# A change to a kernel

A Trainium2 kernel in raw Bass. Each change is traced through the code before it is run; then its result is given, and at the end why.

## The inputs

From the reference program:

~~~python
kernel_name = 'mk_adj_preln_d4_adj_r2_9d6167'
~~~

The reference program's inputs, by name, type and shape:

~~~text
x: float32 [4096, 128]
adj: float32 [4096, 4096]
L0_gnn_t: float32 [1]
L0_gnn_alpha: float32 [1]
L0_gnn_W: float32 [128, 128]
L0_gnn_b: float32 [128]
L1_gnn_ff0_w: float32 [2, 128, 128]
L1_gnn_ff1_w: float32 [2, 128, 128]
L1_gnn_attn_w: float32 [2, 256]
L1_gnn_g1: float32 [128]
L1_gnn_b1: float32 [128]
L1_gnn_g2: float32 [128]
L1_gnn_b2: float32 [128]
L2_gnn_cmt_weight: float32 [4096]
L2_gnn_W: float32 [128, 128]
L2_gnn_a: float32 [256]
~~~

## The kernel

This version passes the check below. Parts that the changes do not touch are left out, as marked.

~~~python
from contextlib import ExitStack
import concourse.bass as bass
from concourse import mybir
P = 128
ALU = mybir.AluOpType
ACT = mybir.ActivationFunctionType
F32 = mybir.dt.float32
U8 = mybir.dt.uint8
AX_X = mybir.AxisListType.X
EPS = 1e-5
class Steps:
    def __init__(self, eng, sem):
        self.eng, self.sem, self.done, self.extra = eng, sem, 0, None
    def mark(self, ins):
        ins.then_inc(self.sem, 1)
        self.done += 1
    def wait(self):
        self.eng.wait_ge(self.sem, self.done if self.extra is None else self.extra + self.done)
    def then(self, ins):
        self.mark(ins)
        self.wait()
    def enter(self, turn, per_turn):
        self.start, self.per_turn, self.extra = self.done, per_turn, turn * per_turn
    def leave(self, turns):
        assert self.done - self.start == self.per_turn, (self.done - self.start, self.per_turn)
        self.done, self.extra = self.start + self.per_turn * turns, None
def graph_layers(nc, x, adj, adj_t, diag, alpha, w0_t, bias0, ff0, ff0_t, ff1_t, attn, g1, b1, g2, b2,
                 w2, w2_t, a2, out, inputs1):
    N, D = x.shape
    T = N // P
    Q = 4
    S = T // Q
    QC = S * P
    DW = D + 1
    PW = D + 4
    HEADS = 2
    BANK = 512
    NB = (S + 2) // 3
    STREAM = 4
    DEEP = 8
    EB = 3
    WEIGHTS = 15
    with ExitStack() as ctx:
        def sb(name, shape, dt=F32):
            return ctx.enter_context(nc.sbuf_tensor(name, shape, dt))
        def sem(name):
            return ctx.enter_context(nc.semaphore(name))
        mask = sb("mask", [P, T * N], U8)
        X = sb("X", [P, T, D])
        G = sb("G", [P, 2, T, DW])
        ring = sb("ring", [P, 5, QC])
        U = sb("U", [P, S * DW])
        V = sb("V", [P, S, D])
# ... lines 54 to 67 left out
        inv = sb("inv", [P, S])
        zero = sb("zero", [P, S])
        dsub = sb("dsub", [P, T])
        R = ring[:, 0, :]
        E = [ring[:, 1 + i, :] for i in range(EB)]
# ... lines 73 to 95 left out
        acc = ctx.enter_context(nc.psum_tensor("acc", [P, NB, BANK], F32))
        turn = ctx.enter_context(nc.psum_tensor("turn", [P, 2 * BANK], F32))
        mix = ctx.enter_context(nc.psum_tensor("mix", [P, NB, BANK], F32))
# ... lines 99 to 101 left out
        SLOPE = {1: 0.01, 2: 0.01, 3: 0.2}
        rank = {1: score1[:, :, 0], 2: score1[:, :, 1], 3: score2[:, :, 0]}
        row = {1: score1[:, :, 2], 2: score1[:, :, 3], 3: score2[:, :, 1]}
        EARLY = T - S
        early_top = {1: 1, 3: 4}
        late_top = {1: 2, 2: 3, 3: 5}
        kept_rows = {1: 2, 2: 6, 3: 11}
# ... lines 109 to 137 left out
        block = ctx.enter_context(nc.Block())
        def fixed(v):
            return isinstance(v, int)
        def span(t, start, n):
            return t[:, start:start + n] if fixed(start) else t[:, bass.ds(start, n)]
        def blocks(t, q, n=S, at=0):
            return span(t, q * S + at, n)
        def width(b):
            return min(3, S - 3 * b)
        def quarters(eng, first, last, body, steps=None, per_turn=0):
            with eng.Fori(first, last + 1) as q:
                if steps:
                    steps.enter(q - first if first else q, per_turn)
                body(q)
            if steps:
                steps.leave(last + 1 - first)
        def wait(eng, signal, count):
            if not fixed(count) or count > 0:
                eng.wait_ge(signal, count)
        @block.sync
        def _(sp):
            def load_x(q):
                sp.dma_start(X[:, q * S:(q + 1) * S, :],
                             x[q * QC:(q + 1) * QC, :].rearrange("(s p) d -> p s d", p=P)).then_inc(x_loaded[q], 16)
            def stream(src, slots, loaded, used, h, q, some=range(T)):
                L = len(loaded)
# ... lines 164 to 172 left out
            def layer0(q, some=range(T)):
                stream(adj_t, lambda s: ring[:, s, :], slot_loaded, slot_used, 0, q, some)
            def layer3(q):
                stream(adj, lambda s: stream3[:, s, :], deep_loaded, deep_used, 4, q)
# ... lines 177 to 210 left out
        def _(pool):
            nc.gpsimd.memset(ident[:, :], 0.0).then_inc(ident_zero, 1)
            pool.wait_ge(ident_zero, 1)
            nc.gpsimd.affine_select(out=ident[:, :], in_=ident[:, :], compare_op=ALU.not_equal, fill=1.0,
                                    base=0, pattern=[[-1, P]], channel_multiplier=1).then_inc(consts_made, 1)
        @block.tensor
        def _(pe):
            def products(n, k, lhs, g, done, fix):
                for s in range(S):
# ... lines 220 to 222 left out
                    if k == 0 and s % 3 == 0:
                        wait(pe, acc_taken, n * NB - NB + b + 1 if not (fixed(n) and n == 0) else 0)
                    mm = pe.matmul(acc[:, b, (s % 3) * DW:(s % 3) * DW + DW], lhs[:, s * P:(s + 1) * P], g,
                                   start=(k == 0 and s % 3 == 0), stop=(k == T - 1), skip_group_check=True)
# ... lines 227 to 232 left out
            def spread(col, dst):
                return pe.transpose(dst, col.broadcast_to([P, P]), ident[:, :])
            def turn_v():
                for s in range(S):
                    mm = pe.transpose(turn[:, s * P:(s + 1) * P], V[:, s, :], ident[:, :])
                return mm
            def feed(p, weights, wide, spreads, posts):
                def turned():
                    pe.wait_ge(f_norm, p + 1)
                    wait(pe, rows_kept, spreads)
                    turn_v().then_inc(f_turned, 1)
                def project():
                    pe.wait_ge(f_wide, p + 1)
                    if fixed(p) and p == 2 * Q:
                        pe.wait_ge(bias_made, late_top[2])
                    wait(pe, f_placed, p)
                    wait(pe, post_done, posts)
                    for s in range(S):
                        mm = pe.matmul(mix[:, s // 3, (s % 3) * PW:(s % 3) * PW + wide],
                                       U[:, s * P:(s + 1) * P], weights, start=True, stop=True,
                                       skip_group_check=True)
                    mm.then_inc(f_projected, 1)
                return turned, project
            def post1(j, spreads, feeds):
                def turned():
                    pe.wait_ge(n_norm, j + 1)
                    pe.wait_ge(rows_kept, spreads)
                    turn_v().then_inc(n_turned, 1)
                def apply(h):
                    pe.wait_ge(n_wide, j + 1)
                    pe.wait_ge(f_placed, feeds)
                    for s in range(S):
                        mm = pe.matmul(mixed[:, s * P:(s + 1) * P], U[:, s * P:(s + 1) * P], ff1T[:, h, :],
                                       start=True, stop=True, skip_group_check=True)
                    mm.then_inc(ff_done, 1)
                return turned, apply
            def spread_top(i):
                pe.wait_ge(top_placed, i)
                spread(top, one).then_inc(top_spread, 1)
            def spread_rows(m, feeds=0):
                wait(pe, f_wide, feeds)
                pe.wait_ge(rq_ready, m + 1)
                wait(pe, rows_kept, m)
                for s in range(S):
                    mm = spread(rq[:, s:s + 1], turn[:, s * P:(s + 1) * P])
                mm.then_inc(rows_spread, 1)
            def run(h, q, hooks):
                n = q + h * Q
                for k in range(T):
                    if h == 0:
                        pe.wait_ge(slot_loaded[k % STREAM], (q * (T // STREAM) + k // STREAM + 1) * 16)
                        pe.wait_ge(mask_made, q * T + k + 1)
                        if fixed(q) and q == 0 and k % S == 0:
                            pe.wait_ge(f_placed, k // S + 1)
                        lhs, used = ring[:, k % STREAM, :], slot_used
                    elif h == 4:
                        pe.wait_ge(deep_loaded[k % DEEP], (q * (T // DEEP) + k // DEEP + 1) * 16)
                        if fixed(q) and q == 0 and k % S == 0:
                            pe.wait_ge(f_norm, 4 * Q + k // S + 1)
                        lhs, used = stream3[:, k % DEEP, :], deep_used
                    else:
                        pe.wait_ge(e_made, (n - Q) * T + k + 1)
                        if fixed(q) and q == 0 and k % S == 0:
                            pe.wait_ge(g_scaled[k // S], h)
                        lhs, used = E[k % EB], e_used
                        if k == 0 and h != 2 and not (fixed(q) and q == 0):
                            pe.wait_ge(fixed_v, fixes[h])
                    products(n, k, lhs, G[:, h % 2, k, :], used, fixes[h] if h in fixes and fixed(q) and q == 0 else 0)
                    if k in hooks:
                        hooks[k]()
            pe.wait_ge(consts_made, 1)
            pe.wait_ge(w0_loaded, 16)
            own = [feed(p, w0T, D, 0, 0) for p in range(Q)]
            own[0][0]()
            own[0][1]()
            def scores_behind_projections():
                pe.wait_ge(weights_loaded, 16 * WEIGHTS)
                pe.wait_ge(f_placed, Q)
                for h, raw in enumerate(ff0raw + [w2raw]):
                    mm = pe.matmul(one[:, 2 * h:2 * h + 2], raw, attnc[:, 2 * h:2 * h + 2], start=True, stop=True,
                                   skip_group_check=True)
                mm.then_inc(qv_summed, 1)
            run(0, 0, {2: own[1][0], 4: own[1][1], 9: own[2][0], 12: own[2][1], 17: own[3][0], 20: own[3][1],
                       28: scores_behind_projections})
            def stage0(q, more={}):
                turned, project = feed(Q + q - 1, proj1, PW, 0, q)
                run(0, q, {19: turned, 22: project} | more)
            pe.wait_ge(qv_placed, 1)
            quarters(pe, 1, Q - 2, stage0)
            stage0(Q - 1, {25: lambda: spread_top(early_top[1]), 28: lambda: spread_rows(0)})
            def stage1(q):
                m = q + kept_rows[1]
                first = fixed(q) and q == 0
                turned, project = feed(q + 2 * Q, ff0T1, D, m, q + Q)
                if first:
                    own = feed(2 * Q - 1, proj1, PW, 1, Q)
                    hooks = {16: own[0], 18: own[1], 20: lambda: spread_top(late_top[1]), 22: lambda: spread_rows(1),
                             25: lambda: spread_top(late_top[2]), 27: turned, 29: lambda: spread_rows(m, 2 * Q + 1), 30: project}
                else:
                    rows_turned, apply = post1(q - 1, m, q + 2 * Q)
                    hooks = {10: rows_turned, 12: lambda: apply(0), 23: turned, 26: project, 27: lambda: spread_rows(m, q + 2 * Q + 1)}
                run(1, q, hooks)
            stage1(0)
            quarters(pe, 1, Q - 1, stage1)
            def stage2(q):
                m = q + kept_rows[2]
                first = fixed(q) and q == 0
                rows_turned, apply = post1(q - 1 + Q, m, 3 * Q if first else q - 1 + 3 * Q)
                hooks = {10: rows_turned, 12: lambda: apply(0 if first else 1)}
                if not first:
                    turned, project = feed(q - 1 + 3 * Q, proj2, D + 2, m, q + 2 * Q)
                    hooks.update({23: turned, 25 if fixed(q) else 29: project})
                if fixed(q) and q == Q - 1:
                    hooks[28] = lambda: spread_top(early_top[3])
                    hooks[30] = lambda: spread_rows(m)
                else:
                    hooks[27] = lambda: spread_rows(m, 0 if first else q + 3 * Q)
                run(2, q, hooks)
            stage2(0)
            pe.wait_ge(qv2_placed, 1)
            quarters(pe, 1, Q - 2, stage2)
            stage2(Q - 1)
            def spread_mean():
                pe.wait_ge(mean_ready, 1)
                pe.wait_ge(f_placed, 4 * Q)
                pe.matmul(mixed[:, 0:D], hmean.broadcast_to([P, P]), proj2[:, 0:D], start=True, stop=True)\
                    .then_inc(mean_spread, 1)
            rows_turned, apply = post1(2 * Q - 1, kept_rows[3] - 1, 4 * Q - 1)
            turned, project = feed(4 * Q - 1, proj2, D + 2, kept_rows[3] - 1, 3 * Q)
            run(3, 0, {9: rows_turned, 11: lambda: apply(1), 19: turned, 21: project,
                       22: lambda: spread_top(late_top[3]), 23: lambda: spread_rows(kept_rows[3] - 1), 26: spread_mean,
                       28: lambda: spread_rows(kept_rows[3])})
            def stage3(q):
                run(3, q, {28: lambda: spread_rows(q + kept_rows[3])})
            quarters(pe, 1, Q - 2, stage3)
            run(3, Q - 1, {})
            run(4, 0, {})
            quarters(pe, 1, Q - 1, lambda q: run(4, q, {}))
        @block.scalar
        def _(act):
            def settle():
                act.copy(seen, ident[:, 0:1])
            def ready(func):
                act.activation(warm[func], ident[:, 0:1], func)
            def normalise(dst, src, mul, add, func, done):
                for s in range(S):
                    ins = act.activation(dst(s), src(s), func, bias=add(s), scale=mul(s))
                if done is not None:
                    ins.then_inc(done, 1)
            def local(t):
                return lambda s: t[:, s:s + 1]
            def of_v(s):
                return V[:, s, :]
            def deviation(got, n, done):
                act.wait_ge(got, n)
                act.activation(dev[:, :], var[:, :], ACT.Sqrt).then_inc(done, 1)
            def widen(got, n, done, scale_=None, bias_=None, halves=None):
                act.wait_ge(got, n)
                for c in range(2):
                    src, dst = turn[:, c * BANK:(c + 1) * BANK], U[:, c * BANK:(c + 1) * BANK]
                    if halves is not None:
                        ins = act.activation(dst, src, ACT.Identity, accum_out=hpart[c])
                    elif scale_ is not None:
                        ins = act.activation(dst, src, ACT.Identity, bias=bias_, scale=scale_)
                    else:
                        ins = act.copy(dst, src)
                ins.then_inc(done, 1)
            def feed(h, p, q, between=()):
                def of_x(s):
                    return blocks(X, q, 1, s)[:, 0, :]
                if h == 2:
                    act.wait_ge(rows_kept, 1)
                    def known(i):
                        return lambda s: blocks(norms[:, i, :], q, 1, s)
                    settle()
                    normalise(of_v, of_x, known(0), known(1), ACT.Relu, f2_in)
                    act.wait_ge(f2_in, q + Q + 1)
                    normalise(of_v, of_v, known(2), known(3), ACT.Identity, f_norm)
                else:
                    deviation(f_var, p - Q + 1 if h > 2 else p + 1, f_dev)
                    act.wait_ge(f_scale, p - Q + 1 if h > 2 else p + 1)
                    settle()
                    if h == 4:
                        normalise(lambda s: blocks(G[:, 0, :, :], q, 1, s)[:, 0, 0:D], of_x, local(scale), local(shift),
                                  ACT.Relu, f_norm)
                        return
                    normalise(of_v, of_x, local(scale), local(shift), ACT.Relu, f2_in if h == 1 else f_norm)
                    if h == 1:
                        deviation(f2_var, q + 1, f2_dev)
                        act.wait_ge(f2_scale, q + 1)
                        normalise(of_v, of_v, local(scale), local(shift), ACT.Identity, f_norm)
                if h in (1, 2):
                    widen(f_turned, p + 1, f_wide, g1c, b1c)
                elif h == 3:
                    wait(act, half_summed, 0 if fixed(q) and q == 0 else q * 1)
                    widen(f_turned, p + 1, f_wide, halves=True)
                else:
                    widen(f_turned, p + 1, f_wide)
                for step in between:
                    step()
                act.wait_ge(f_projected, p + 1)
                for b in range(NB):
                    c = width(b)
                    got = mix[:, b, 0:c * PW].rearrange("p (s d) -> p s d", d=PW)
                    ins = act.copy(blocks(G[:, h % 2, :, :], q, c, 3 * b)[:, :, 0:D], got[:, :, 0:D])
                    if h == 1:
                        ins = act.copy(blocks(score1, q, c, 3 * b), got[:, :, D:D + 4])
                    if h == 3:
                        ins = act.copy(blocks(score2, q, c, 3 * b), got[:, :, D:D + 2])
                ins.then_inc(f_placed, 1)
            def early_exponentials(h):
                s_ = SLOPE[h]
                ready(ACT.Exp)
                act.wait_ge(bias_made, early_top[h])
                act.activation(G[:, h % 2, 0:EARLY, D], rank[h][:, 0:EARLY], ACT.Exp, bias=vbias, scale=s_).then_inc(v_made, 1)
                act.activation(rank[h][:, 0:EARLY], rank[h][:, 0:EARLY], ACT.Exp, bias=wbias, scale=1.0 - s_).then_inc(w_made, 1)
                act.wait_ge(rq_shifted, fixes[h])
                act.activation(rq[:, :], rq[:, :], ACT.Exp, scale=-(1.0 - s_)).then_inc(rq_ready, 1)
            def exponentials(h):
                s_ = SLOPE[h]
                lo = EARLY if h in fixes else 0
                ready(ACT.Exp)
                act.wait_ge(bias_made, late_top[h])
                act.activation(G[:, h % 2, lo:T, D], rank[h][:, lo:T], ACT.Exp, bias=vbias, scale=s_).then_inc(v_made, 1)
                act.activation(rank[h][:, lo:T], rank[h][:, lo:T], ACT.Exp, bias=wbias, scale=1.0 - s_).then_inc(w_made, 1)
                act.wait_ge(row_shifted, h)
                act.activation(row[h], row[h], ACT.Exp, scale=-(1.0 - s_)).then_inc(r_made, 1)
            def late_rows(h):
                s_ = SLOPE[h]
                exponentials(h)
                act.wait_ge(fall_made, fixes[h])
                act.activation(fold, fold, ACT.Exp).then_inc(fold_made, 1)
                rows_columns(kept_rows[h] - 1, h, 0)
                act.activation(vfix, fall, ACT.Exp, scale=s_)
                act.activation(wfix, fall, ACT.Exp, scale=1.0 - s_).then_inc(fix_made, 1)
                act.wait_ge(rows_spread, kept_rows[h])
                act.wait_ge(e_made, (h - 1) * Q * T + EARLY)
                rows_out()
            def scale_g(h, part):
                act.wait_ge(v_made, early_top[h])
                for j in range(part * S, (part + 1) * S):
                    g = G[:, h % 2, j, :]
                    ins = act.activation(g[:, 0:D], g[:, 0:D], ACT.Copy, scale=g[:, D:D + 1])
                ins.then_inc(g_scaled[part], 1)
            def put_right(h):
                act.wait_ge(fix_made, fixes[h])
                act.activation(rank[h][:, 0:EARLY], rank[h][:, 0:EARLY], ACT.Copy, scale=wfix).then_inc(fixed_w, 1)
                act.wait_ge(e_used, (h - 1) * Q * (T - 1) + EARLY)
                for c in range(Q - 1):
                    g = G[:, h % 2, c * S:(c + 1) * S, :]
                    ins = act.activation(g, g, ACT.Copy, scale=vfix)
                ins.then_inc(fixed_v, 1)
            def rows_columns(m, h, q):
                if fixed(q) and q == 0:
                    act.wait_ge(r_made, h)
                wait(act, rows_spread, m)
                act.copy(rq[:, :], blocks(row[h], q)).then_inc(rq_ready, 1)
            def rows_out():
                act.copy(R[:, 0:BANK], turn[:, 0:BANK])
                act.copy(R[:, BANK:2 * BANK], turn[:, BANK:2 * BANK]).then_inc(rows_kept, 1)
            def rows_copy(h, q):
                act.wait_ge(rows_spread, q + kept_rows[h])
                act.wait_ge(e_made, (q + (h - 1) * Q) * T)
                rows_out()
            def next_columns(h, q):
                rows_columns(q + kept_rows[h] - 1, h, q)
            def divide(n, lonely=None):
                act.wait_ge(inv_ready, n + 1)
                settle()
# ... lines 502 to 504 left out
                ready(ACT.Sqrt)
            def layer_input(q):
                settle()
                normalise(of_v, lambda s: blocks(X, q, 1, s)[:, 0, :],
                          lambda s: blocks(norms[:, 0, :], q, 1, s), lambda s: blocks(norms[:, 1, :], q, 1, s),
                          ACT.Relu, input_made)
                act.wait_ge(input_made, q + 1)
                act.dma_start(span(inputs1, q * QC, QC), V[:, :, :].rearrange("p s d -> p (s d)")).then_inc(saved, 16)
            def take(n):
                wait(act, post_done, n)
                for b in range(NB):
                    w = width(b) * DW
                    act.wait_ge(acc_summed[b], n + 1)
                    act.copy(U[:, b * 3 * DW:b * 3 * DW + w], acc[:, b, 0:w]).then_inc(acc_taken, 1)
            def post1(h, q, beside=()):
                j = q + h * Q
                take(j + Q)
                divide(j + Q)
                for step in beside:
                    step()
                deviation(n_var, j + 1, n_dev)
                act.wait_ge(n_scale, j + 1)
                if h == 0:
                    act.wait_ge(saved, 16 * (q + 1) if fixed(q) else q * 16 + 16)
                    settle()
                normalise(of_v, lambda s: U3[:, s, 0:D], local(scale), local(shift), ACT.Identity, n_norm)
                act.wait_ge(n_norm, j + 1)
                widen(n_turned, j + 1, n_wide, g2c, b2c)
                ready(ACT.Exp)
                act.wait_ge(ff_done, j + 1)
                act.activation(V[:, :, :], mixed3, ACT.Exp)
                act.activation(mixed3, mixed3, ACT.Relu).then_inc(exp_made, 1)
                if h == 0:
                    act.wait_ge(elu_made, q + 1)
                    act.activation(V[:, :, :], V[:, :, :], ACT.Copy, bias=-1.0, scale=1.0 / HEADS).then_inc(half_made, 1)
                    act.wait_ge(post_done, j + Q + 1)
                else:
                    ready(ACT.Sqrt)
# ... lines 543 to 547 left out
            def post0(q):
                act.wait_ge(f_turned, q + Q)
                settle()
                act.activation(V[:, :, :], blocks(G[:, 0, :, :], q)[:, :, 0:D], ACT.Copy, scale=restc).then_inc(own_made, 1)
                take(q)
                divide(q)
            def stage0(q):
                post0(q - 1)
                act.wait_ge(post_done, q)
                feed(1, q - 1 + Q, q - 1)
            act.wait_ge(weights_loaded, 16 * WEIGHTS)
            act.wait_ge(qv_placed, 1)
            quarters(act, 1, Q - 1, stage0)
            early_exponentials(1)
            act.wait_ge(rows_spread, 1)
            act.wait_ge(slot_used, (Q - 1) * (T - 1) + T - STREAM + 1)
            rows_out()
            post0(Q - 1)
            scale_g(1, 2)
            act.wait_ge(post_done, Q)
            feed(1, 2 * Q - 1, Q - 1)
            late_rows(1)
            next_columns(1, 1)
            feed(2, 2 * Q, 0, [lambda: put_right(1), lambda: layer_input(0), lambda: rows_copy(1, 1)])
            def stage1(q, following):
                next_columns(*following)
                post1(0, q - 1)
                feed(2, q + 2 * Q, q, [lambda: layer_input(q), lambda: rows_copy(*following)])
            exponentials(2)
            quarters(act, 1, Q - 2, lambda q: stage1(q, (1, q + 1)))
            stage1(Q - 1, (2, 0))
            next_columns(2, 1)
            post1(0, Q - 1)
            rows_copy(2, 1)
            def stage2(q, between, beside=()):
                post1(1, q - 1, beside)
                act.wait_ge(post_done, q + 2 * Q)
                feed(3, q - 1 + 3 * Q, q - 1, between)
            def stage2_rows(q):
                next_columns(2, q + 1)
                stage2(q, [lambda: rows_copy(2, q + 1)])
            quarters(act, 1, Q - 2, stage2_rows)
            stage2(Q - 1, [])
            early_exponentials(3)
            act.wait_ge(rows_spread, kept_rows[3] - 1)
            act.wait_ge(e_made, 2 * Q * T)
            rows_out()
            stage2(Q, [], [lambda: scale_g(3, 1), lambda: scale_g(3, 2)])
            late_rows(3)
            next_columns(3, 1)
            put_right(3)
            rows_copy(3, 1)
            def stage3(q, rows=True):
                n = q - 1 + 3 * Q
                if rows:
                    next_columns(3, q + 1)
                take(n)
                divide(n, mean2)
                act.wait_ge(post_done, q + 3 * Q)
                feed(4, q - 1 + 4 * Q, q - 1)
                if rows:
                    rows_copy(3, q + 1)
# ... lines 610 to 613 left out
            def store(q):
                take(q + 4 * Q)
                act.wait_ge(post_done, q + 4 * Q + 1)
                act.dma_start(span(out.rearrange("(t p) d -> p t d", p=P), q * S, S), V[:, :, :]).then_inc(stored, 16)
            quarters(act, 0, Q - 1, store)
        @block.vector
        def _(dve):
# ... lines 621 to 625 left out
            def wide(t):
                return t[:, :].unsqueeze(2).broadcast_to([P, S, D])
            def statistics(src, made):
                def half():
                    for s in range(S // 2):
                        dve.bn_stats(stats[:, s, :], src(s))
                def rest():
# ... lines 633 to 640 left out
                    st.then(dve.tensor_scalar(squares, squares, 1.0 / D, EPS, ALU.mult, ALU.add))
                    dve.scalar_tensor_tensor(var[:, :], apart, 0.25, squares, ALU.mult, ALU.add).then_inc(made, 1)
                return [half, rest]
            def scales(got, n, done, keep=None):
                dve.wait_ge(got, n)
                st.then(dve.reciprocal(scale[:, :], dev[:, :]))
# ... lines 647 to 653 left out
                ins.then_inc(done, 1)
            def feed(h, p, q):
                c = p - Q + 1 if h > 2 else p + 1
                def first_scales():
                    wait(dve, f_norm, p)
                    scales(f_dev, c, f_scale, keep=(0, q) if h == 1 else None)
                def input_ready():
                    dve.wait_ge(f2_in, q + 1)
                def second_scales():
                    scales(f2_dev, q + 1, f2_scale, keep=(2, q))
                def halves():
                    dve.wait_ge(f_wide, p + 1)
                    wait(dve, half_summed, 0 if fixed(q) and q == 0 else q * 1)
                    dve.scalar_tensor_tensor(hmean, hpart[0], hpart[1], hmean, ALU.add, ALU.add).then_inc(half_summed, 1)
                steps = statistics(lambda s: blocks(X, q, 1, s)[:, 0, :], f_var) + [first_scales]
                if h == 1:
                    half, rest = statistics(of_v, f2_var)
                    steps += [lambda: (input_ready(), half()), rest, second_scales]
                if h == 3:
                    steps += [halves]
                return steps
            def of_v(s):
                return V[:, s, :]
            def early_of(h):
                def first():
                    dve.wait_ge(f_placed, (2 * Q if h == 1 else 4 * Q) - 1)
                    dve.reduce_max(top, rank[h][:, 0:EARLY], AX_X).then_inc(top_placed, 1)
                def second():
                    i = early_top[h]
                    dve.wait_ge(top_spread, i)
                    wait(dve, w_made, i - 1)
                    st.then(dve.reduce_max(first_top, one, AX_X))
                    biases(h, first_top)
                    wait(dve, rows_spread, kept_rows[h] - 2)
                    dve.tensor_scalar(rq[:, :], row[h][:, 0:S], first_top, 0.0, ALU.add, ALU.max).then_inc(rq_shifted, 1)
                return [first, second]
            def biases(h, largest):
                dve.tensor_scalar(vbias, largest, -SLOPE[h], None, ALU.mult)
                dve.tensor_scalar(wbias, largest, -(1.0 - SLOPE[h]), None, ALU.mult).then_inc(bias_made, 1)
            def top_of(h):
                late = h in fixes
                def first():
                    dve.wait_ge(f_placed, 2 * Q if h < 3 else 4 * Q)
                    dve.reduce_max(top, rank[h][:, EARLY if late else 0:T], AX_X).then_inc(top_placed, 1)
                def second():
                    i = late_top[h]
                    dve.wait_ge(top_spread, i)
                    dve.wait_ge(w_made, i - 1)
                    if late:
                        dve.wait_ge(fold_made, fixes[h] - 1) if fixes[h] > 1 else None
                    st.then(dve.reduce_max(bigc, one, AX_X))
                    if late:
                        st.then(dve.tensor_tensor(bigc, bigc, first_top, ALU.max))
                    biases(h, bigc)
                    if late:
                        a = row[h][:, 0:S]
                        dve.tensor_tensor(fall, first_top, bigc, ALU.subtract)
                        dve.tensor_scalar(fold, a, first_top, None, ALU.add)
                        st.then(dve.tensor_scalar(later, a, bigc, None, ALU.add))
                        dve.scalar_tensor_tensor(fold, fold, SLOPE[h], fold, ALU.mult, ALU.max)
                        st.then(dve.scalar_tensor_tensor(later, later, SLOPE[h], later, ALU.mult, ALU.max))
                        dve.tensor_tensor(fold, fold, later, ALU.subtract).then_inc(fall_made, 1)
                    dve.tensor_scalar(row[h], row[h], bigc, 0.0, ALU.add, ALU.max).then_inc(row_shifted, 1)
                return [first, second]
            def scale_sums(h):
                dve.wait_ge(fold_made, fixes[h])
                for b in range(NB):
                    if b < NB - 1:
                        dve.wait_ge(acc_paused[b], fixes[h])
                    else:
                        dve.wait_ge(e_used, (h - 1) * Q * (T - 1) + EARLY)
                    c = width(b)
                    sums = acc[:, b, 0:c * DW].rearrange("p (s d) -> p s d", d=DW)
                    f = fold[:, 3 * b:3 * b + c].unsqueeze(2).broadcast_to([P, c, DW])
                    dve.tensor_tensor(sums, sums, f, ALU.mult).then_inc(acc_scaled, 1)
            def scale_g(h, part):
                if part == 0:
                    dve.wait_ge(v_made, early_top[h] if h in fixes else late_top[h])
                elif part == Q - 1:
                    dve.wait_ge(v_made, late_top[h])
                gp = G[:, h % 2, part * S:(part + 1) * S, :]
                v = gp[:, :, D:D + 1].broadcast_to([P, S, D])
                dve.tensor_tensor(gp[:, :, 0:D], gp[:, :, 0:D], v, ALU.mult).then_inc(g_scaled[part], 1)
            def run(h, q, hooks):
                m = q + (h - 1) * Q
                early = fixed(q) and q == 0 and h in fixes
                dve.wait_ge(rows_kept, q + kept_rows[h] - (1 if early else 0))
                if early:
                    dve.wait_ge(w_made, early_top[h])
                elif fixed(q) and q == 0:
                    dve.wait_ge(w_made, late_top[h])
                elif h in fixes:
                    dve.wait_ge(fixed_w, fixes[h])
                for k in range(T):
                    if early and k == EARLY:
                        dve.wait_ge(rows_kept, kept_rows[h])
                        dve.wait_ge(w_made, late_top[h])
                    if k >= EB:
                        dve.wait_ge(e_used, m * (T - 1) + k - EB + 1)
                    elif fixed(q) and m == 0:
                        if k < EB - 1:
                            dve.wait_ge(slot_used, Q * (T - 1) - 1 + k)
                        else:
                            dve.wait_ge(acc_summed[NB - 1], Q)
                    elif k == 0:
                        wait(dve, e_used, m * (T - 1))
                    elif k == 1:
                        dve.wait_ge(acc_summed[NB - 1], m + Q)
                    dve.scalar_tensor_tensor(E[k % EB], R, rank[h][:, k:k + 1], span(mask, q * QC + k * N, QC),
                                             ALU.max, ALU.mult).then_inc(e_made, 1)
                    if k in hooks:
                        hooks[k]()
            def diagonal(q, s):
                return span(mask, q * (S * (N + P)) + s * (N + P), P)
            def at(ks, steps):
                assert len(ks) == len(steps)
                return dict(zip(ks, steps))
# ... lines 771 to 777 left out
            for q in range(1, Q):
                dve.wait_ge(x_loaded[q], 16)
            def masks(q, hooks):
                for k in range(T):
                    dve.wait_ge(slot_loaded[k % STREAM], (q * (T // STREAM) + k // STREAM + 1) * 16)
                    dve.tensor_scalar(span(mask, q * QC + k * N, QC), ring[:, k % STREAM, :], 0.0, None,
                                      ALU.is_gt).then_inc(mask_made, 1)
                    if k in hooks:
                        hooks[k]()
# ... lines 787 to 797 left out
            dve.wait_ge(consts_made, 1)
            def post0(q):
                def divisors():
                    dve.wait_ge(acc_taken, (q + 1) * NB)
                    st.then(dve.tensor_scalar(inv[:, :], Ud, alphac, restc, ALU.mult, ALU.add))
                    st.then(dve.tensor_scalar(zero[:, :], inv[:, :], 0.0, None, ALU.is_equal))
                    st.then(dve.tensor_tensor(inv[:, :], inv[:, :], zero[:, :], ALU.add))
                    st.mark(dve.reciprocal(inv[:, :], inv[:, :]))
                    st.then(dve.tensor_scalar(zero[:, :], zero[:, :], -1.0, 1.0, ALU.mult, ALU.add))
                    st.then(dve.tensor_tensor(inv[:, :], inv[:, :], zero[:, :], ALU.mult))
                    dve.wait_ge(own_made, q + 1)
                    dve.scalar_tensor_tensor(Uf, Uf, alphac, V3, ALU.mult, ALU.add).then_inc(inv_ready, 1)
                def bias():
                    dve.wait_ge(divided, q + 1)
                    st.then(dve.tensor_tensor(Uf, Uf, bias0_b.unsqueeze(1).broadcast_to([P, S, D]), ALU.add))
                def add():
                    dve.scalar_tensor_tensor(blocks(X, q), Uf, 0.0, blocks(X, q), ALU.max, ALU.add)\
                        .then_inc(post_done, 1)
                    dve.wait_ge(post_done, q + 1)
                def self_loops():
                    dve.wait_ge(mask_made, (q + 1) * T)
                    for s in range(S):
                        ins = dve.tensor_tensor(diagonal(q, s), diagonal(q, s), ident[:, :], ALU.max)
                    st.mark(ins)
                return [divisors, bias, add, self_loops]
            def stage0(q, more={}):
                post, fed = post0(q - 1), feed(1, q - 1 + Q, q - 1)
                masks(q, at([1, 4, 5, 17, 6, 7, 9, 12, 13, 15], post + fed) | more)
            quarters(dve, 1, Q - 2, stage0, st, STAGE0)
            early = early_of(1)
            stage0(Q - 1, {27: early[0], 29: early[1], 30: lambda: scale_g(1, 0), 31: lambda: scale_g(1, 1)})
            def post1(h, q):
                j = q + h * Q
                n = j + Q
                def divisors():
                    dve.wait_ge(acc_taken, (n + 1) * NB)
                    dve.reciprocal(inv[:, :], Ud).then_inc(inv_ready, 1)
                def residual():
                    dve.wait_ge(divided, n + 1)
                    if h == 1:
                        dve.wait_ge(back, 16 * (q + 1))
                    st.then(dve.tensor_tensor(Uf, Uf, V3, ALU.add))
                def scal():
                    if h == 0:
                        dve.wait_ge(f_norm, q + 2 * Q + 1)
                    else:
                        dve.wait_ge(f_norm, q + 3 * Q)
                    scales(n_dev, j + 1, n_scale)
                def elu():
                    dve.wait_ge(exp_made, j + 1)
                    ins = dve.scalar_tensor_tensor(V3, V3, 1.0, mixed3, ALU.min, ALU.add)
                    if h == 0:
                        ins.then_inc(elu_made, 1)
                    else:
                        st.mark(ins)
                def add():
                    if h == 0:
                        dve.wait_ge(half_made, q + 1)
                        ins = dve.tensor_tensor(blocks(X, q), blocks(X, q), V3, ALU.add)
                    else:
                        st.wait()
                        ins = dve.scalar_tensor_tensor(blocks(X, q), V3, 1.0 / HEADS, blocks(X, q), ALU.mult, ALU.add)
                    ins.then_inc(post_done, 1)
                    dve.wait_ge(post_done, n + 1)
                def own_pattern():
                    dve.wait_ge(e_made, (n - Q + 1) * T)
                    for s in range(S):
                        ins = dve.scalar_tensor_tensor(diagonal(q, s), ident[:, :], blocks(dsub, q, 1, s),
                                                       diagonal(q, s), ALU.mult, ALU.add)
                    st.mark(ins)
                steps = [divisors, residual] + statistics(lambda s: U3[:, s, 0:D], n_var) + [scal, elu, add]
                return steps if h == 0 else steps + [own_pattern]
            def scaling(h):
                return {2 + 5 * (i - 1): lambda i=i: scale_g(h, i) for i in range(1, Q)}
            def late_steps(h):
                second = top_of(h)[1]
                return lambda: (second(), scale_g(h, Q - 1), scale_sums(h))
            other, last = top_of(2), post0(Q - 1)
            run(1, 0, at([1, 3, 5, 6, 7, 9, 12, 13, 15, 21, 23, 26, 28, 31],
                         last[:-1] + feed(1, 2 * Q - 1, Q - 1) + [top_of(1)[0], late_steps(1)] + other + last[-1:]))
            quarters(dve, 1, Q - 1, lambda q: run(1, q, at([1, 3, 4, 6, 8, 16, 19], post1(0, q - 1))), st, STAGE1)
            dve.wait_ge(f_placed, 3 * Q)
            scale_g(2, 0)
            run(2, 0, at([1, 3, 4, 6, 8, 16, 19], post1(0, Q - 1)) | scaling(2))
            dve.wait_ge(w2_loaded, 16)
            dve.tensor_copy(proj2[:, D:D + 1], qv[:, 5:6])
            dve.tensor_copy(proj2[:, D + 1:D + 2], qv[:, 4:5]).then_inc(qv2_placed, 1)
            def stage2(q, more={}):
                run(2, q, at([1, 3, 4, 6, 8, 15, 16, 11, 18, 19, 21, 28],
                             post1(1, q - 1) + feed(3, q - 1 + 3 * Q, q - 1)) | more)
            quarters(dve, 1, Q - 2, stage2, st, STAGE2)
            stage2(Q - 1, dict(zip((30, 31), early_of(3))))
            scale_g(3, 0)
            def mean_of_all():
                dve.wait_ge(half_summed, Q)
                dve.tensor_scalar(hmean, hmean, 1.0 / N, None, ALU.mult).then_inc(mean_ready, 1)
            def keep_mean():
                dve.wait_ge(mean_spread, 1)
                dve.tensor_copy(mean2, mixed[:, 0:D]).then_inc(mean_kept, 1)
            last = post1(1, Q - 1)
            run(3, 0, at([1, 3, 4, 6, 8, 14, 15, 16, 17, 19, 21, 22, 23, 25, 27, 29],
                         last[:-1] + feed(3, 4 * Q - 1, Q - 1) + [top_of(3)[0], late_steps(3), mean_of_all, keep_mean]
                         + [lambda: st.mark(dve.memset(G[:, 0, :, D], 1.0)) or last[-1]()]))
            def post2(q):
                def divisors():
                    dve.wait_ge(acc_taken, (q + 3 * Q + 1) * NB)
                    st.then(dve.tensor_scalar(zero[:, :], Ud, 0.0, None, ALU.is_equal))
                    st.then(dve.tensor_tensor(inv[:, :], Ud, zero[:, :], ALU.add))
                    dve.reciprocal(inv[:, :], inv[:, :]).then_inc(inv_ready, 1)
                def sum_():
                    dve.wait_ge(divided, q + 3 * Q + 1)
                    st.then(dve.tensor_tensor(Uf, Uf, V3, ALU.add))
                def add():
                    dve.scalar_tensor_tensor(blocks(X, q), Uf, 0.0, blocks(X, q), ALU.max, ALU.add)\
                        .then_inc(post_done, 1)
                    dve.wait_ge(post_done, q + 3 * Q + 1)
                return [divisors, sum_, add]
            def stage3(q):
                run(3, q, at([1, 4, 6, 8, 11, 13], post2(q - 1) + feed(4, q - 1 + 4 * Q, q - 1)))
            quarters(dve, 1, Q - 2, stage3, st, STAGE3)
            stage3(Q - 1)
            for step in post2(Q - 1) + feed(4, 5 * Q - 1, Q - 1):
                step()
            def post3(q):
                dve.wait_ge(acc_taken, (q + 4 * Q + 1) * NB)
                st.then(dve.tensor_scalar(zero[:, :], Ud, 0.0, None, ALU.is_equal))
                st.then(dve.tensor_tensor(inv[:, :], Ud, zero[:, :], ALU.add))
                st.then(dve.reciprocal(inv[:, :], inv[:, :]))
                st.then(dve.tensor_scalar(zero[:, :], zero[:, :], -1.0, 1.0, ALU.mult, ALU.add))
# ... lines 927 to 933 left out
def kernel(**inputs):
# ... lines 935 to 949 left out
    for name, a in given.items():
        a = np.ascontiguousarray(a)
        arrays[f"in_{name}"] = a
        args.append(nc.dram_tensor(f"in_{name}", a.shape, mybir.dt.from_np(a.dtype), kind="ExternalInput").ap())
    args.append(nc.dram_tensor("out_x", g["x"].shape, F32, kind="ExternalOutput").ap())
    args.append(nc.dram_tensor("inputs1", (P, g["x"].size // P), F32, kind="Internal").ap())
# ... lines 956 to 959 left out
~~~

## The check

Each version is built for the chip and then run in the instruction-level simulator with its race detector on. The run must end, and the outputs must be finite and agree with the reference within bounds. A version can fail by a data race, a semaphore race, a deadlock, NaN or inf, wrong values, a read of memory that it has not written, or a refusal by the build. The simulator fills memory that was never written with NaN and refuses most reads of bytes that still belong to an earlier tile.

## Change 1, to the kernel above

~~~diff
--- before.py
+++ after.py
@@ -312,7 +312,7 @@
                     mm = pe.matmul(one[:, 2 * h:2 * h + 2], raw, attnc[:, 2 * h:2 * h + 2], start=True, stop=True,
                                    skip_group_check=True)
                 mm.then_inc(qv_summed, 1)
-            run(0, 0, {2: own[1][0], 4: own[1][1], 9: own[2][0], 12: own[2][1], 17: own[3][0], 20: own[3][1],
+            run(0, 0, {2: own[1][0], 4: own[1][1], 10: own[2][0], 13: own[2][1], 18: own[3][0], 21: own[3][1],
                        28: scores_behind_projections})
             def stage0(q, more={}):
                 turned, project = feed(Q + q - 1, proj1, PW, 0, q)
@@ -327,10 +327,10 @@
                 if first:
                     own = feed(2 * Q - 1, proj1, PW, 1, Q)
                     hooks = {16: own[0], 18: own[1], 20: lambda: spread_top(late_top[1]), 22: lambda: spread_rows(1),
-                             25: lambda: spread_top(late_top[2]), 27: turned, 29: lambda: spread_rows(m, 2 * Q + 1), 30: project}
+                             25: lambda: spread_top(late_top[2]), 27: turned, 28: lambda: spread_rows(m, 2 * Q + 1), 30: project}
                 else:
                     rows_turned, apply = post1(q - 1, m, q + 2 * Q)
-                    hooks = {10: rows_turned, 12: lambda: apply(0), 23: turned, 26: project, 27: lambda: spread_rows(m, q + 2 * Q + 1)}
+                    hooks = {11: rows_turned, 13: lambda: apply(0), 23: turned, 26: project, 27: lambda: spread_rows(m, q + 2 * Q + 1)}
                 run(1, q, hooks)
             stage1(0)
             quarters(pe, 1, Q - 1, stage1)
@@ -341,7 +341,7 @@
                 hooks = {10: rows_turned, 12: lambda: apply(0 if first else 1)}
                 if not first:
                     turned, project = feed(q - 1 + 3 * Q, proj2, D + 2, m, q + 2 * Q)
-                    hooks.update({23: turned, 25 if fixed(q) else 29: project})
+                    hooks.update({24: turned, 26 if fixed(q) else 29: project})
                 if fixed(q) and q == Q - 1:
                     hooks[28] = lambda: spread_top(early_top[3])
                     hooks[30] = lambda: spread_rows(m)
@@ -359,8 +359,8 @@
                     .then_inc(mean_spread, 1)
             rows_turned, apply = post1(2 * Q - 1, kept_rows[3] - 1, 4 * Q - 1)
             turned, project = feed(4 * Q - 1, proj2, D + 2, kept_rows[3] - 1, 3 * Q)
-            run(3, 0, {9: rows_turned, 11: lambda: apply(1), 19: turned, 21: project,
-                       22: lambda: spread_top(late_top[3]), 23: lambda: spread_rows(kept_rows[3] - 1), 26: spread_mean,
+            run(3, 0, {9: rows_turned, 11: lambda: apply(1), 19: turned, 20: project,
+                       21: lambda: spread_top(late_top[3]), 23: lambda: spread_rows(kept_rows[3] - 1), 26: spread_mean,
                        28: lambda: spread_rows(kept_rows[3])})
             def stage3(q):
                 run(3, q, {28: lambda: spread_rows(q + kept_rows[3])})
@@ -397,7 +397,7 @@
                     else:
                         ins = act.copy(dst, src)
                 ins.then_inc(done, 1)
-            def feed(h, p, q, between=()):
+            def feed(h, p, q, between=(), ahead=None):
                 def of_x(s):
                     return blocks(X, q, 1, s)[:, 0, :]
                 if h == 2:
@@ -421,6 +421,8 @@
                         deviation(f2_var, q + 1, f2_dev)
                         act.wait_ge(f2_scale, q + 1)
                         normalise(of_v, of_v, local(scale), local(shift), ACT.Identity, f_norm)
+                if ahead is not None:
+                    ahead()
                 if h in (1, 2):
                     widen(f_turned, p + 1, f_wide, g1c, b1c)
                 elif h == 3:
@@ -442,7 +444,6 @@
                 ins.then_inc(f_placed, 1)
             def early_exponentials(h):
                 s_ = SLOPE[h]
-                ready(ACT.Exp)
                 act.wait_ge(bias_made, early_top[h])
                 act.activation(G[:, h % 2, 0:EARLY, D], rank[h][:, 0:EARLY], ACT.Exp, bias=vbias, scale=s_).then_inc(v_made, 1)
                 act.activation(rank[h][:, 0:EARLY], rank[h][:, 0:EARLY], ACT.Exp, bias=wbias, scale=1.0 - s_).then_inc(w_made, 1)
@@ -451,7 +452,6 @@
             def exponentials(h):
                 s_ = SLOPE[h]
                 lo = EARLY if h in fixes else 0
-                ready(ACT.Exp)
                 act.wait_ge(bias_made, late_top[h])
                 act.activation(G[:, h % 2, lo:T, D], rank[h][:, lo:T], ACT.Exp, bias=vbias, scale=s_).then_inc(v_made, 1)
                 act.activation(rank[h][:, lo:T], rank[h][:, lo:T], ACT.Exp, bias=wbias, scale=1.0 - s_).then_inc(w_made, 1)
@@ -565,15 +565,15 @@
             post0(Q - 1)
             scale_g(1, 2)
             act.wait_ge(post_done, Q)
-            feed(1, 2 * Q - 1, Q - 1)
+            feed(1, 2 * Q - 1, Q - 1, [lambda: ready(ACT.Exp)])
             late_rows(1)
             next_columns(1, 1)
-            feed(2, 2 * Q, 0, [lambda: put_right(1), lambda: layer_input(0), lambda: rows_copy(1, 1)])
+            feed(2, 2 * Q, 0, [lambda: put_right(1), lambda: rows_copy(1, 1), lambda: layer_input(0)],
+                 ahead=lambda: exponentials(2))
             def stage1(q, following):
                 next_columns(*following)
                 post1(0, q - 1)
                 feed(2, q + 2 * Q, q, [lambda: layer_input(q), lambda: rows_copy(*following)])
-            exponentials(2)
             quarters(act, 1, Q - 2, lambda q: stage1(q, (1, q + 1)))
             stage1(Q - 1, (2, 0))
             next_columns(2, 1)
@@ -587,12 +587,12 @@
                 next_columns(2, q + 1)
                 stage2(q, [lambda: rows_copy(2, q + 1)])
             quarters(act, 1, Q - 2, stage2_rows)
-            stage2(Q - 1, [])
+            stage2(Q - 1, [lambda: ready(ACT.Exp)])
             early_exponentials(3)
             act.wait_ge(rows_spread, kept_rows[3] - 1)
             act.wait_ge(e_made, 2 * Q * T)
             rows_out()
-            stage2(Q, [], [lambda: scale_g(3, 1), lambda: scale_g(3, 2)])
+            stage2(Q, [lambda: ready(ACT.Exp)], [lambda: scale_g(3, 1), lambda: scale_g(3, 2)])
             late_rows(3)
             next_columns(3, 1)
             put_right(3)
@@ -804,7 +804,9 @@
                     st.then(dve.tensor_tensor(inv[:, :], inv[:, :], zero[:, :], ALU.add))
                     st.mark(dve.reciprocal(inv[:, :], inv[:, :]))
                     st.then(dve.tensor_scalar(zero[:, :], zero[:, :], -1.0, 1.0, ALU.mult, ALU.add))
-                    st.then(dve.tensor_tensor(inv[:, :], inv[:, :], zero[:, :], ALU.mult))
+                    st.mark(dve.tensor_tensor(inv[:, :], inv[:, :], zero[:, :], ALU.mult))
+                def own_part():
+                    st.wait()
                     dve.wait_ge(own_made, q + 1)
                     dve.scalar_tensor_tensor(Uf, Uf, alphac, V3, ALU.mult, ALU.add).then_inc(inv_ready, 1)
                 def bias():
@@ -819,13 +821,13 @@
                     for s in range(S):
                         ins = dve.tensor_tensor(diagonal(q, s), diagonal(q, s), ident[:, :], ALU.max)
                     st.mark(ins)
-                return [divisors, bias, add, self_loops]
+                return [divisors, own_part, bias, add, self_loops]
             def stage0(q, more={}):
                 post, fed = post0(q - 1), feed(1, q - 1 + Q, q - 1)
-                masks(q, at([1, 4, 5, 17, 6, 7, 9, 12, 13, 15], post + fed) | more)
+                masks(q, at([2, 3, 5, 6, 18, 7, 8, 10, 12, 13, 15], post + fed) | more)
             quarters(dve, 1, Q - 2, stage0, st, STAGE0)
             early = early_of(1)
-            stage0(Q - 1, {27: early[0], 29: early[1], 30: lambda: scale_g(1, 0), 31: lambda: scale_g(1, 1)})
+            stage0(Q - 1, {26: early[0], 28: early[1], 30: lambda: scale_g(1, 0), 31: lambda: scale_g(1, 1)})
             def post1(h, q):
                 j = q + h * Q
                 n = j + Q
@@ -873,17 +875,17 @@
                 second = top_of(h)[1]
                 return lambda: (second(), scale_g(h, Q - 1), scale_sums(h))
             other, last = top_of(2), post0(Q - 1)
-            run(1, 0, at([1, 3, 5, 6, 7, 9, 12, 13, 15, 21, 23, 26, 28, 31],
+            run(1, 0, at([1, 2, 4, 5, 6, 7, 9, 12, 13, 15, 20, 22, 25, 27, 31],
                          last[:-1] + feed(1, 2 * Q - 1, Q - 1) + [top_of(1)[0], late_steps(1)] + other + last[-1:]))
-            quarters(dve, 1, Q - 1, lambda q: run(1, q, at([1, 3, 4, 6, 8, 16, 19], post1(0, q - 1))), st, STAGE1)
+            quarters(dve, 1, Q - 1, lambda q: run(1, q, at([1, 3, 5, 7, 9, 17, 20], post1(0, q - 1))), st, STAGE1)
             dve.wait_ge(f_placed, 3 * Q)
             scale_g(2, 0)
-            run(2, 0, at([1, 3, 4, 6, 8, 16, 19], post1(0, Q - 1)) | scaling(2))
+            run(2, 0, at([1, 3, 5, 8, 10, 17, 20], post1(0, Q - 1)) | scaling(2))
             dve.wait_ge(w2_loaded, 16)
             dve.tensor_copy(proj2[:, D:D + 1], qv[:, 5:6])
             dve.tensor_copy(proj2[:, D + 1:D + 2], qv[:, 4:5]).then_inc(qv2_placed, 1)
             def stage2(q, more={}):
-                run(2, q, at([1, 3, 4, 6, 8, 15, 16, 11, 18, 19, 21, 28],
+                run(2, q, at([1, 3, 5, 7, 9, 16, 17, 12, 19, 20, 22, 29],
                              post1(1, q - 1) + feed(3, q - 1 + 3 * Q, q - 1)) | more)
             quarters(dve, 1, Q - 2, stage2, st, STAGE2)
             stage2(Q - 1, dict(zip((30, 31), early_of(3))))
@@ -913,7 +915,7 @@
                     dve.wait_ge(post_done, q + 3 * Q + 1)
                 return [divisors, sum_, add]
             def stage3(q):
-                run(3, q, at([1, 4, 6, 8, 11, 13], post2(q - 1) + feed(4, q - 1 + 4 * Q, q - 1)))
+                run(3, q, at([1, 6, 8, 11, 14, 17], post2(q - 1) + feed(4, q - 1 + 4 * Q, q - 1)))
             quarters(dve, 1, Q - 2, stage3, st, STAGE3)
             stage3(Q - 1)
             for step in post2(Q - 1) + feed(4, 5 * Q - 1, Q - 1):
~~~

### Trace

1. Hunks in diff order.
 - PE `run(0, 0)`: `own[2]` and `own[3]` hooks go one trip later (10, 13, 18, 21); `turn`, `mix`, `f_turned`, `f_projected`.
 - PE `stage1`: first turn's `spread_rows(m, 2 * Q + 1)` 29 to 28; later turns' `rows_turned`/`apply` 10/12 to 11/13.
 - PE `stage2`: `turned`/`project` 23/25 to 24/26.
 - PE `run(3, 0)`: `project` 20, `spread_top(late_top[3])` 21.
 - ACT `feed`: new `ahead` call between the normalisation and `widen`.
 - ACT `early_exponentials`, `exponentials`: `ready(ACT.Exp)` dropped; it reappears as a `between` step in three feeds.
 - ACT: `exponentials(2)` moves into `feed(2, 2 * Q, 0, ...)` as `ahead`; `rows_copy(1, 1)` goes before `layer_input(0)`.
 - DVE `post0`: `divisors` split, `own_part` starts with `st.wait()`; five steps.
 - DVE `stage0`: eleven positions; early hooks 26 and 28.
 - DVE `run(1, 0)`: fifteen positions.
 - DVE `stage1`, `run(2, 0)`, `stage2`, `stage3`: later positions.

2. Sizes. Hook keys reach 31 and `run` divides T by STREAM and DEEP, which fits T = 32, S = 8, Q = 4, EARLY = T - S = 24. NB = (8 + 2) // 3 = 3 and EB = 3. No buffer grows, so no space sum is needed.

3. PE `run(0, 0)`. Do the later projections starve `pe.wait_ge(f_placed, k // S + 1)`? k = 8 needs 2, and `own[1][1]` is at 4. k = 16 needs 3, and `own[2][1]` is at 13. k = 24 needs 4, and `own[3][1]` is at 21. Each is issued before its wait. The DVE side of layer 0's first quarter is left out.

4. `post0` split. `divisors` marks the same six instructions as before; the last is now `st.mark(...)` and `own_part` opens with `st.wait()`. Is `inv` or the `Uf` update read too early? `Uf, alphac, V3` does not read `inv`, and its `inv_ready` increment comes after the wait for the marked multiply. The per-turn mark count is unchanged, so the `leave` assertion sees what it saw. Between hooks 2 and 3 nothing else marks. Closed by `st.wait()`.

5. DVE `stage0`. post0 gives 5 steps and feed(1) gives 6: 11, matching [2, 3, 5, 6, 18, 7, 8, 10, 12, 13, 15]. `self_loops` gets 18, `second_scales` 15, before the PE's `turned` at 19. In the last turn `early[0]` is at 26 while the PE waits at hook 25 for `top_placed`. DVE mask 26 needs slot 2 reloaded, which needs product 22 only. `early[1]` at 28 needs slot 0 reloaded after product 24, and the PE has passed 25. The PE's `spread_rows(0)` at 28 follows mask 28, so `rq_shifted` can come. No cycle here.

6. DVE `run(1, 0)`. Count: `last[:-1]` is 4 (divisors, own_part, bias, add), feed(1) 6, `top_of(1)[0]`, `late_steps(1)`, `other` 2, `last[-1:]` 1: 15 in total, equal to 15 positions. Assignment:
 - 1, 2, 4, 5: post0.
 - 6, 7, 9, 12, 13, 15: feed.
 - 20: `top_of(1)[0]`.
 - 22: `late_steps(1)`.
 - 25, 27: `other`.
 - 31: `self_loops`.
 In the passing code `late_steps(1)` stood at 23. A hook runs after the trip's E is issued: `if k in hooks: hooks[k]()` follows `.then_inc(e_made, 1)`.

7. Does `top_of(1)[0]` at 20 hold? It waits `f_placed` 8, which needs the PE's `own[1]` at 18. DVE has made e_made = 21, so the PE can run through k = 20 and its hooks at 16 and 18. Then `spread_top(late_top[1])` at PE hook 20 waits `top_placed` 2, which DVE gives at its hook 20. This closes.

8. `late_steps(1)` at 22 runs `second()`, `scale_g(1, 3)`, `scale_sums(1)`. `second()` waits `top_spread` 2 (PE hook 20) and `w_made` 1, both reachable. It raises `bias_made` to 2, `fall_made` and `row_shifted`. ACT's `late_rows(1)` then goes through `exponentials(1)`, `fold_made` and `rows_columns(1, 1, 0)`, so `rq_ready` reaches 2 and the PE's `spread_rows(1)` at 22 proceeds. `scale_g(1, 3)` waits `v_made` 2, given by ACT.

9. Then `scale_sums(1)`. For b = 2 = NB - 1: `dve.wait_ge(e_used, (h - 1) * Q * (T - 1) + EARLY)`, that is e_used >= 24. Who brings e_used to 24? The incrementing line inside `products` is left out, but its count is fixed by printed waits: `dve.wait_ge(e_used, m * (T - 1) + k - EB + 1)` frees slot k % 3 at count k - 2 when product k - 3 is done, so product k gives k + 1. Count 24 therefore takes product 23.

10. What does product 23 need? `pe.wait_ge(e_made, (n - Q) * T + k + 1)` with h = 1, q = 0, n = 4: e_made >= 24. At DVE hook 22, trips k = 0..22 have been issued: e_made = 23. Trip 23's E comes after the hook on the same DVE queue, and the DVE stream is waiting inside that hook. So DVE waits for e_used 24, the PE waits for e_made 24, and neither moves.

11. Could another engine break it? `e_made` is incremented only in DVE's `run`; no loop turn or earlier layer adds to it, since h = 1, q = 0 is its first use (m = 0). `e_used` is the PE's per-product count. The `acc_paused` waits for b = 0, 1 come before it; their increment is left out, and if it also belongs to product 23 the stop merely comes at b = 0. With the old position 23, e_made is 24 at the hook and product 23 can run. `run(3, 0)` confirms the constraint: there `late_steps(3)` is still at 23 (7 + 4 + 1 steps before it, list entry 23). The finding holds on every schedule.

12. The moved `exponentials(2)`, taken as if step 10 were absent. It waits `bias_made` 3, from DVE hook 27, after `spread_top(3)` at PE hook 25, which needs `top_placed` from DVE hook 25. DVE trip 27 needs e_used 25 (product 24), already past. The PE's `turned` at 27 needs `f_norm` 9, raised before `ahead`. `spread_rows(2, 9)` at 28 needs `f_wide` 9, after `ahead`; ACT reaches it. It writes only column D of `G[:, 0]`, disjoint from the feed's `0:D`. No fault here.

13. `rows_copy(1, 1)` before `layer_input(0)` waits `rows_spread` 3 (PE 28) and e_made 32. DVE trip 31 needs e_used 29, given by product 28. The dropped `ready` calls only write `warm`, and `wait_ge(bias_made, ...)` still guards the bias reads.

14. Weighing: the layer 0 moves, the split of `post0` and the moved exponentials close. The move of `late_steps(1)` from 23 to 22 puts a wait for product 23 ahead of the E that product 23 consumes. That is a cycle between DVE and PE, certain in the first quarter of layer 1. The forecast is a hang.

Verdict before the run: it deadlocks (chance of passing: 3 in 100).

### Result

The version deadlocked.

~~~text
DeadlockException: Deadlock detected!
simulate(): machine quiescent with 53 timeline(s) still parked — deadlock:
  core 0 I-2211: parked on SemWait { wait: SyncWait { sync_type: semaphore, id: 169, ant_name: Some("e_made"), wait_mode: sem_ge_imm, wait_value: Some(24), wait_reg: None }, receive_overhead_ns: 29 }
  core 0 I-396: parked on SemWait { wait: SyncWait { sync_type: semaphore, id: 107, ant_name: Some("saved"), wait_mode: sem_ge_imm, wait_value: Some(64), wait_reg: None }, receive_overhead_ns: 0 }
  core 0 I-5881: parked on SemWait { wait: SyncWait { sync_type: semaphore, id: 169, ant_name: Some("e_made"), wait_mode: sem_ge_imm, wait_value: Some(24), wait_reg: None }, receive_overhead_ns: 8 }
[cut]
~~~

## Trying a fix

Step 10 found it. The two instructions parked on `e_made` at 24 fit the PE's wait for product 23 and the DVE's `scale_sums(1)` chain, which cannot get `e_used` 24. The wait on `saved` for 64 is likely downstream; the message is cut. Hook 22 of `run(1, 0)` must return to 23.

~~~diff
--- before.py
+++ after.py
@@ -876,5 +876,5 @@
                 return lambda: (second(), scale_g(h, Q - 1), scale_sums(h))
             other, last = top_of(2), post0(Q - 1)
-            run(1, 0, at([1, 2, 4, 5, 6, 7, 9, 12, 13, 15, 20, 22, 25, 27, 31],
+            run(1, 0, at([1, 2, 4, 5, 6, 7, 9, 12, 13, 15, 20, 23, 25, 27, 31],
                          last[:-1] + feed(1, 2 * Q - 1, Q - 1) + [top_of(1)[0], late_steps(1)] + other + last[-1:]))
             quarters(dve, 1, Q - 1, lambda q: run(1, q, at([1, 3, 5, 7, 9, 17, 20], post1(0, q - 1))), st, STAGE1)
~~~

At hook 23 the DVE has issued E 0 to 23, so product 23 runs and `e_used` reaches 24. Fifteen positions stay, in the same order and with the same marks. Behind it lie paths not yet run: `exponentials(2)` ahead of `widen`, which gets `bias_made` 3 from hook 27, and `spread_top(late_top[3])` at 21, which needs only DVE hook 22 and so product 19. Both close on paper; left-out lines keep some doubt. Chance of passing: 88 in 100.

The patched version passed the check.

The pass confirms that hook 23 removes the cycle; on a chip it was not run. It cures the fault, giving up one trip's advance of `late_steps(1)`; no other hunk was tested alone. The cause ties `scale_sums(1)` to an `e_made` wait, but it waits on `fold_made`, `acc_paused` and `e_used`, and the printed part of the message shows none of these; the second is likely ACT's `late_rows`. "needs only DVE hook 22 and so product 19" is false: `top_of(3)[0]` waits for `f_placed` 16, which the PE's `project` at 20 must feed.

## Why change 1 failed

The deciding rule comes from the code: an in-order stream cannot wait for a consumer of work it has yet to issue. Before the change, the hook's place after trip 23 protected these lines. A chip would wait on the same semaphores and hang (not run); the debugging page of the Trainium skill lists unsatisfiable semaphore waits as a cause of hangs.

The trace in hindsight. Steps 9 and 10 decided it.

Step 12, "It writes only column D of `G[:, 0]`", is false: `exponentials(2)` also overwrites `rank[2]` and `row[2]`. Step 11, "the PE's per-product count", is false as a general count: the waits use T - 1 = 31 per quarter for 32 products; up to count 24 the arithmetic holds.

Step 8 stops short of `late_rows`' own wait for `e_made` 24. The increments of `e_used` and `acc_paused` lie in left-out lines; step 9 inferred the first from printed waits. The patched version's pass shows the moved exponentials and the `post0` split acceptable to the check as part of the whole.

To carry over. When a hook is moved earlier in an unrolled producer loop, compare each count it waits for with the items already issued at that trip: a wait for the consumer's product 23 cannot stand before the producer's trip 23.
